# A change to a kernel

A Trainium2 kernel in raw Bass. Each change is traced through the code before it is run; then its result is given, and at the end why.

## The inputs

From the reference program:

~~~python
kernel_name = 'mk_gnn_preln_d2_gnn_r32_1e99b1'
~~~

The reference program's inputs, by name, type and shape:

~~~text
x: float32 [50000, 128]
src: int32 [25000]
dst: int32 [25000]
L0_gnn_W0: float32 [128, 128]
L0_gnn_b0: float32 [128]
L0_gnn_cw0: float32 [4]
L0_gnn_cb0: float32 [1]
L0_gnn_a0: float32 [1]
L0_gnn_g0: float32 [128]
L0_gnn_be0: float32 [128]
L0_gnn_blank0: float32 [128]
L0_gnn_W1: float32 [128, 128]
L0_gnn_b1: float32 [128]
L0_gnn_cw1: float32 [4]
L0_gnn_cb1: float32 [1]
L0_gnn_a1: float32 [1]
L0_gnn_g1: float32 [128]
L0_gnn_be1: float32 [128]
L0_gnn_blank1: float32 [128]
L1_gnn_W_msg: float32 [128, 128]
L1_gnn_b_msg: float32 [128]
L1_gnn_W_ih: float32 [384, 128]
L1_gnn_W_hh: float32 [384, 128]
L1_gnn_b_ih: float32 [384]
L1_gnn_b_hh: float32 [384]
~~~

## The kernel

This version passes the check below. Parts that the changes do not touch are left out, as marked.

~~~python
from contextlib import ExitStack
import concourse.bass as bass
from concourse import mybir
F32 = mybir.dt.float32
BF16 = mybir.dt.bfloat16
I32 = mybir.dt.int32
ALU = mybir.AluOpType
ACT = mybir.ActivationFunctionType
AX = mybir.AxisListType
P = 128
N, D, E = 50000, 128, 25000
LO, HI = 128, 392
NPAD = LO * HI
EC = 196
EPAD = P * EC
EREM = E - (P - 1) * EC
RT = 8
NCH = NPAD // (P * RT)
LASTP = (N - (NCH - 1) * P * RT) // RT
EQ = EC // NCH
# ... lines 21 to 51 left out
def chunk_loop(eng, body, n=NCH, steps=None, per=0, peel=2):
    for i in range(peel):
        body(i, i % 2, i // 2)
    def both(k):
        body(2 * k + peel, 0, k + peel // 2)
        body(2 * k + peel + 1, 1, k + peel // 2)
    engine_loop(eng, (n - peel) // 2, both, steps, 2 * per)
    if n % 2:
        body(n - 1, 0, n // 2)
def two_halves(eng, first, second, half=EPAD // CW, tail=0):
    for c in range(3):
        first(c, c % 2, c // 2)
    def a(k):
        first(2 * k + 3, 1, k + 1)
        first(2 * k + 4, 0, k + 2)
    engine_loop(eng, half // 2 - 1, a)
    second(half, 1, half // 2)
    def b(k):
        second(2 * k + half + 1, 0, k + (half + 1) // 2)
        second(2 * k + half + 2, 1, k + (half + 1) // 2)
    engine_loop(eng, (half - tail) // 2, b)
    for c in range(2 * half - tail, 2 * half):
        second(c, c % 2, c // 2)
def behind(par, use, lag):
    return (par - lag) % 2, use - (lag + 1 - par) // 2
# ... lines 77 to 83 stand in the diff
    def pb(name, shape, dt=F32, c=ctx):
        return c.enter_context(nc.psum_tensor(name, shape, dt))
    def sem(name):
        return ctx.enter_context(nc.semaphore(name))
    def dram(name, shape, dt=F32):
        return nc.dram_tensor(name, shape, dt).ap()
    h_tab = [dram("h0_tab", (NPAD, D)), dram("h1_tab", (NPAD, D))]
    o_tab = [dram("o0_tab", (NPAD, D)), dram("o1_tab", (NPAD, D))]
    x2_tab = dram("x2_tab", (NPAD, IDW))
    ht_tab = dram("ht_tab", (D, NPAD))
    msg_tab = [dram("msg0_tab", (NPAD, D)), dram("msg1_tab", (NPAD, D))]
    node_tab = dram("node_tab", (NPAD, 2), I32)
    sort_tab = dram("sort_tab", (EPAD, 2), I32)
    with ctx:
        ident = sb("ident", [P, P])
        identb = sb("identb", [P, P], BF16)
        ones = sb("ones", [P, P])
        ones_last = sb("ones_last", [P, P])
        later = sb("later", [P, P])
# ... lines 103 to 133 left out
        with c1:
# ... lines 135 to 147 left out
            def _(sp):
                sp.wait_ge(s_ms, 2)
                m = (P - 1) * EC
                for t, s, o in ((edge_src, src, 0), (edge_dst, dst, 1)):
# ... lines 152 to 157 left out
                loads.append(sp.dma_start(edge_dst[1:P, 0:1], dst[0:m].rearrange("(p j) -> p j", j=EC)[:, EC - 1:EC],
                                          allow_slow_non_contiguous=True))
                for i in range(2):
                    W, b, cw, cb, a, g, be, bl = conv[i]
# ... lines 162 to 218 left out
                for i in range(2):
                    st.mark(nc.vector.tensor_tensor(blank_p[i][:], pbl[i][:], bb[i][:], ALU.add))
                st.wait()
                for i in range(2):
                    st.mark(nc.vector.tensor_scalar(blank_o[i][:], blank_p[i][:], cwb[i][:, 0:1], cbb[i][:, 0:1],
                                                    ALU.mult, ALU.add))
                for m in range(1, 4):
                    st.wait()
                    for i in range(2):
                        st.mark(nc.vector.scalar_tensor_tensor(blank_o[i][:], blank_p[i][:], cwb[i][:, m:m + 1],
                                                               blank_o[i][:], ALU.mult, ALU.add))
                st.wait()
                for i in range(2):
                    st.mark(nc.vector.tensor_copy(filled[i][:].rearrange("p (t f) -> p t f", f=D),
                                                  blank_o[i][:].unsqueeze(1).to_broadcast([P, RT, D])))
                st.wait()
            @block.tensor
            def _(pe):
# ... lines 237 to 244 stand in the diff
        s_pad = sem("s2_pad")
        s_stat = sem("s2_stat")
        s_root = sem("s2_root")
        s_cols = sem("s2_cols")
        s_rows = sem("s2_rows")
        s_hout = [sem("s2_h0"), sem("s2_h1")]
        s_dv2 = sem("s2_dve")
        s_tick = sem("s2_tick")
        s_all = sem("s2_allsrc")
        s_dig = sem("s2_digits")
        s_stage = sem("s2_stage")
        s_low = sem("s2_low")
        s_hot = sem("s2_hot")
        s_hotT = sem("s2_hotT")
        s_hotc = sem("s2_hotc")
        s_cnt = sem("s2_cnt")
        s_run = sem("s2_run")
        s_look = sem("s2_look")
        s_red = sem("s2_red")
        cnt_lo = sb("cnt_lo", [P, EQ, HI])
        c2 = ExitStack()
        with c2:
# ... lines 267 to 277 left out
            hot_lo = sb("hot_lo", [P, 2, EQ, P], BF16, c2)
            hot_hi = sb("hot_hi", [P, 2, EQ, HI], BF16, c2)
            dig = sb("dig", [P, 2, EQ], F32, c2)
# ... lines 281 to 283 left out
            before = sb("before", [P, EC], F32, c2)
            sums = sb("sums", [P, 2, EQ], F32, c2)
# ... lines 286 to 289 left out
            psL = [pb(f"psL{i}", [P, HI], F32, c2) for i in range(EQ)]
            block = c2.enter_context(nc.Block())
            DV = 2 * RT + 4 + EQ
            @block.sync
            def _(sp):
                sp.wait_ge(s_pad, 1)
                sp.dma_start(allsrc[:, 0:E], src.partition_broadcast(P)).then_inc(s_all, 16)
                xf = x[0:(NCH - 1) * P * RT, :].rearrange("(c p t) f -> c p t f", p=P, t=RT)
# ... lines 298 to 305 left out
                chunk_loop(sp, load, NCH - 1)
                sp.wait_ge(s_xfree[0], NCH // 2 + 1)
                sp.wait_ge(s_pad, 2)
                sp.dma_start(xb[0][0:LASTP], x[(NCH - 1) * P * RT:N, :].rearrange("(p t) f -> p t f", t=RT)
                             ).then_inc(s_xin[0], 16)
                for q in range(2):
                    sp.dma_start(of[q][NCH - 1], filled[q][:]).then_inc(s_fill, 16)
                sp.wait_ge(s_fill, 16 * 2 * NCH)
            @block.gpsimd
            def _(pool):
                nc.gpsimd.memset(allsrc[:, E:EPAD], NPAD).then_inc(s_pad, 1)
                pool.wait_ge(s_dig, 1)
                pool.sem_inc(s_tick, 1)
                def chunk(i, par, use):
                    pool.wait_ge(s_red, EQ * i)
                    pool.sem_inc(s_tick, 1)
                    nc.gpsimd.tensor_copy(dig[:, par, :], hif[:, bass.ds(EQ * i, EQ)]).then_inc(s_stage, 1)
                    pool.wait_ge(s_stage, i + 1)
                    pool.sem_inc(s_tick, 1)
# ... lines 325 to 334 stand in the diff
                ev = allsrc[:, :].rearrange("p (q j) -> p q j", j=EC)
                st.mark(nc.vector.memset(cnt_lo[:, 0], 0.0))
                st.mark(nc.vector.tensor_copy(srcf[:], edge_src[:, 0:EC]))
                st.mark(nc.vector.tensor_scalar(tmpi[:], edge_src[:, 0:EC], LO - 1, None, ALU.bitwise_and))
                st.wait()
                st.mark(nc.vector.tensor_copy(lof[:], tmpi[:]))
                st.wait()
                st.mark(nc.vector.tensor_scalar(tmpi[:], edge_src[:, 0:EC], 7, None, ALU.logical_shift_right))
                st.wait()
                st.mark(nc.vector.tensor_copy(hif[:], tmpi[:]))
                st.mark(nc.vector.tensor_scalar(earlier[:], iota_w[:, 0:P], iota_p[:, 0:1], None, ALU.is_lt))
                st.wait()
                dve.sem_inc(s_dig, 1)
                dve.sem_inc(s_run, 1)
                dve.sem_inc(s_red, EQ)
                dve.wait_ge(s_all, 16)
                def reduce(i, par):
                    for q in range(EQ):
                        dve.wait_ge(s_look, EQ * i + q + 1)
                        dve.wait_ge(s_red, EQ * i + q + EQ - 1)
                        nc.vector.tensor_tensor_reduce(
                            out=junk2[:, q % 2], in0=psL[q][:], in1=hot_hi[:, par, q, :], scale=1.0, scalar=0.0,
                            op0=ALU.mult, op1=ALU.add, accum_out=sums[:, 0, q:q + 1]).then_inc(s_red, 1)
# ... lines 358 to 365 stand in the diff
                                                ).then_inc(s_low, 1)
                    dve.wait_ge(s_xin[par], 16 * (use + 1))
                    for t in range(RT):
                        st.mark(nc.vector.bn_stats(stats[:, t, :], xb[par][:, t, :]))
                    for q in range(EQ):
                        if q >= 2:
                            dve.wait_ge(s_dv2, st.here() - 1)
                        st.mark(nc.vector.scalar_tensor_tensor(
                            junk[:, q % 2], ev[:, :, bass.ds(EQ * i + q, 1)].rearrange("p q j -> p (q j)"),
                            srcf[:, bass.ds(EQ * i + q, 1)], earlier[:], ALU.is_equal, ALU.mult,
                            accum_out=sums[:, 1, q:q + 1]))
                    dve.wait_ge(s_dv2, st.here() - EQ)
                    dve.sem_inc(s_tick, 1)
                    for t in range(RT):
                        st.mark(nc.vector.bn_aggr(mv[:, par, t, :], stats[:, t, :]))
# ... lines 381 to 386 stand in the diff
                    st.mark(nc.vector.scalar_tensor_tensor(cols[:, par, 1, :], mv[:, par, :, 0], -1.0,
                                                           cols[:, par, 0, :], ALU.mult, ALU.mult))
                    st.wait()
                    dve.sem_inc(s_cols, 1)
                chunk_loop(dve, chunk, NCH, st, DV)
                reduce(NCH - 2, 1)
                st.wait()
                reduce(NCH - 1, 0)
                st.wait()
                st.mark(nc.vector.tensor_tensor(occ[:], within[:], before[:], ALU.add))
                st.wait()
            @block.tensor
            def _(pe):
                def column(j, q, par, start=False):
                    pe.wait_ge(s_low, j + 1)
                    pe.wait_ge(s_hot, j + 1)
                    pe.wait_ge(s_hotc, j)
                    nc.tensor.transpose(psT[:], hot_lo[:, par, q, :], identb[:]).then_inc(s_hotT, 1)
                    pe.wait_ge(s_run, j + 1)
                    nc.tensor.matmul(psC[:], hot_lo[:, par, q, :], hot_hi[:, par, q, :], start=start, stop=True,
                                     skip_group_check=True).then_inc(s_cnt, 1)
                    if not start:
                        look_up(j - 1, (q - 1) % EQ)
# ... lines 410 to 414 left out
                def chunk(i, par, use):
                    for q in range(EQ):
                        column(EQ * i + q, q, par, isinstance(i, int) and i == q == 0)
                chunk_loop(pe, chunk)
                look_up(EC - 1, EQ - 1)
            @block.scalar
            def _(act):
# ... lines 422 to 424 left out
                def column(j, q):
                    act.wait_ge(s_hotT, j + 1)
                    nc.scalar.activation(hotT[:, q % 2, :], psT[:], ACT.Copy).then_inc(s_hotc, 1)
                    act.wait_ge(s_cnt, j + 1)
                    nc.scalar.activation(cnt_lo[:, (q + 1) % EQ, :], psC[:], ACT.Copy).then_inc(s_run, 1)
                def chunk(i, par, use):
                    act.wait_ge(s_stat, i + 1)
                    nc.scalar.activation(root[:, par], mv[:, par, :, 1], ACT.Sqrt, bias=epsc[:, 0:1]
                                         ).then_inc(s_root, 1)
                    if not isinstance(i, int) or i:
                        for q in range(EQ):
                            column(EQ * (i - 1) + q, q)
                    act.wait_ge(s_cols, i + 1)
                    need(act, s_hout[par], 16 * use)
                    for t in range(RT):
                        nc.scalar.activation(hb[par][:, t, :], xb[par][:, t, :], ACT.Relu,
                                             bias=cols[:, par, 1, t:t + 1], scale=cols[:, par, 0, t:t + 1]
                                             ).then_inc(s_rows, 1)
                    act.wait_ge(s_rows, RT * (i + 1))
                    act.sem_inc(s_xfree[par], 1)
                    act.dma_start(hf[bass.ds(i, 1)].rearrange("c p n -> (c p) n"),
                                  hb[par][:].rearrange("p t f -> p (t f)")).then_inc(s_hout[par], 16)
                chunk_loop(act, chunk)
                for q in range(EQ):
# ... lines 449 to 456 stand in the diff
        node_look = sb("node_look", [P, HI, 2], I32)
        pay0 = sb("pay0", [P, EC, 2], I32)
        c3 = ExitStack()
        with c3:
            has = sb("has", [P, HI], F32, c3)
            ones_w = sb("ones_w", [P, HI], F32, c3)
            upto_hi = sb("upto_hi", [P, 2, HI], F32, c3)
            rank = sb("rank", [P, 2, HI], F32, c3)
            late = sb("late", [P, HI], F32, c3)
            ps = [pb(f"ps3_{i}", [P, HI], F32, c3) for i in range(4)]
            block = c3.enter_context(nc.Block())
            @block.vector
            def _(dve):
                st = Steps(dve, s_dv3)
                st.mark(nc.vector.tensor_scalar(has[:], cnt_lo[:, 0], 0.0, None, ALU.is_gt))
                st.mark(nc.vector.memset(ones_w[:], 1.0))
                st.mark(nc.vector.memset(pay0[:, :, 0], 0))
                st.mark(nc.vector.memset(pay0[:, :, 1], -FAR))
                st.mark(nc.vector.tensor_scalar(late[:], iota_w[:], float(LO), iota_p[:, 0:1], ALU.mult, ALU.add))
# ... lines 476 to 496 left out
                st.wait()
                st.mark(nc.vector.tensor_scalar(rank[:, 1], rank[:, 1], float(EPAD), None, ALU.add))
                st.wait()
                st.mark(nc.vector.tensor_tensor(rank[:, 1], rank[:, 1], late[:], ALU.add))
                st.wait()
                st.mark(nc.vector.tensor_copy(node_look[:, :, 0], rank[:, 0]))
                st.mark(nc.vector.tensor_copy(node_look[:, :, 1], rank[:, 1]))
                st.mark(nc.vector.tensor_copy(node_pos[:], rank[:, 1]))
                st.wait()
            @block.tensor
            def _(pe):
                pe.wait_ge(s_dv3, 1)
                for q, m in enumerate((cnt_lo[:, 0], has[:])):
                    nc.tensor.matmul(ps[2 * q][:], ones[:], m, start=True, stop=True).then_inc(s_pe3, 1)
                    nc.tensor.matmul(ps[2 * q + 1][:], later[:], m, start=True, stop=True).then_inc(s_pe3, 1)
            @block.sync
            def _(sp):
                sp.wait_ge(s_dv3, 5)
                sp.dma_start(sort_tab.rearrange("(p j) w -> p j w", j=EC), pay0[:]).then_inc(s_out3, 16)
# ... lines 516 to 523 stand in the diff
            s_tk = sem(name + "_tk")
            ib = sb(name + "_ib", [P, 2, JG], I32, cbuf)
            rb = sb(name + "_rb", [P, 2, JG, 2], I32, cbuf)
            st = Steps(pool, s_cp)
            def group(i, par, use):
                pool.wait_ge(s_dma[par], 16 * JG * use)
                if not scatter:
                    take(i - 2, par)
                st.mark(nc.gpsimd.tensor_copy(ib[:, par], idx[:, bass.ds(JG * i, JG)]))
                if scatter:
                    st.mark(nc.gpsimd.tensor_copy(rb[:, par], cols[:, bass.ds(JG * i, JG), :]))
                st.wait()
                pool.sem_inc(s_tk, 1)
                issue(par)
            def take(i, par):
                st.mark(nc.gpsimd.tensor_copy(cols[:, bass.ds(JG * i, JG), :], rb[:, par]))
                st.wait()
            def issue(par):
                for q in range(JG):
# ... lines 543 to 565 left out
        def convolve(layer):
# ... lines 567 to 579 left out
            with c:
# ... lines 581 to 594 left out
                def _(pool):
# ... lines 596 to 610 left out
                    def scatter(i, par, use):
                        need(pool, s_sc[par], 16 * JG * use)
# ... lines 613 to 621 left out
                    def group(i, par, use):
                        gather(i, par)
                        if not isinstance(i, int) or i:
                            scatter(i - 1, 1 - par, use + par - 1)
                    chunk_loop(pool, group, NG, st, 2)
# ... lines 627 to 630 left out
                def _(act):
                    act.sem_inc(s_halo, 2)
                    bl = blank_p[layer][:].unsqueeze(1)
                    def group(i, par, use):
# ... lines 635 to 641 left out
                        if not isinstance(i, int) or i:
# ... lines 643 to 646 left out
                    chunk_loop(act, group, NG)
                @block.vector
                def _(dve):
# ... lines 650 to 654 left out
                    def group(i, par, use):
# ... lines 656 to 669 left out
                        need(dve, s_sc[par], 16 * JG * use)
# ... lines 671 to 693 left out
                    chunk_loop(dve, group, NG, st, group_marks)
        def statistics(layer, pool_work=None):
# ... lines 696 to 704 left out
            with c:
# ... lines 706 to 717 left out
                def _(sp):
# ... lines 719 to 723 left out
                    chunk_loop(sp, load)
# ... lines 725 to 729 left out
                def _(dve):
                    st = Steps(dve, s_dv)
                    def chunk(i, par, use):
                        dve.wait_ge(s_in[par], 32 * (use + 1))
                        nc.vector.scalar_tensor_tensor(ob[par][:], hb[par][:], ab[layer][:, 0:1], ob[par][:],
                                                       ALU.mult, ALU.add).then_inc(s_u, 1)
                    chunk_loop(dve, chunk)
                    dve.wait_ge(s_pe, NCH)
# ... lines 738 to 759 left out
                def _(act):
                    def chunk(i, par, use):
                        act.wait_ge(s_u, i + 1)
                        act.wait_ge(s_fr[par], use + 1)
                        nc.scalar.activation(sq[par][:], ob[par][:], ACT.Square).then_inc(s_q, 1)
                    chunk_loop(act, chunk)
# ... lines 766 to 768 left out
                def _(pe):
                    for par in range(2):
                        pe.sem_inc(s_fr[par], 1)
                    def chunk(i, par, use):
                        first, last = (isinstance(i, int) and i == v for v in (0, NCH - 1))
                        w = ones_last if last else ones
                        for t, s, ps in ((ob, s_u, psU), (sq, s_q, psQ)):
                            pe.wait_ge(s, i + 1)
                            for q in range(2):
                                ins = nc.tensor.matmul(ps[:], w[:], t[par][:, 512 * q:512 * (q + 1)],
                                                       start=first and q == 0, stop=last and q == 1,
                                                       skip_group_check=True)
                        ins.then_inc(s_pe, 1)
                        pe.wait_ge(s_pe, i + 1)
                        pe.sem_inc(s_fr[par], 1)
                    chunk_loop(pe, chunk)
        bn_s = [sb(f"bn_s{i}", [P, D]) for i in range(2)]
        bn_t = [sb(f"bn_t{i}", [P, D]) for i in range(2)]
        def apply0(pool_work):
# ... lines 788 to 792 left out
            with c:
# ... lines 794 to 798 left out
                def _(sp):
                    def load(i, par, use):
                        need(sp, s_out[par], 16 * use)
# ... lines 802 to 804 left out
                    chunk_loop(sp, load)
# ... lines 806 to 809 left out
                def _(act):
# ... lines 811 to 814 left out
                    chunk_loop(act, store)
                    act.wait_ge(s_out[0], 16 * (NCH // 2 + 1))
                    act.wait_ge(s_out[1], 16 * (NCH // 2))
                @block.vector
                def _(dve):
# ... lines 820 to 822 left out
                    def chunk(i, par, use):
                        dve.wait_ge(s_in[par], 32 * (use + 1))
                        normalise(nc, st, hb[par], ob[par][:], ab[0], sc, sh)
                        st.wait()
                        dve.sem_inc(s_r, 1)
                    chunk_loop(dve, chunk, NCH, st, 4)
        def apply1():
# ... lines 830 to 836 left out
            s_pad = sem("a1_pad")
            c = ExitStack()
            with c:
# ... lines 840 to 847 left out
                m = (NCH - 1) * P * RT
# ... lines 849 to 852 left out
                def _(sp):
                    def load(i, par, use):
                        last = isinstance(i, int) and i == NCH - 1
# ... lines 856 to 859 left out
                        if last:
                            sp.wait_ge(s_pad, 1)
# ... lines 862 to 864 left out
                    chunk_loop(sp, load)
                @block.vector
                def _(dve):
# ... lines 868 to 876 left out
                    def chunk(i, par, use):
                        last = isinstance(i, int) and i == NCH - 1
                        dve.wait_ge(s_in[par], 48 * (use + 1) + (16 if last else 0))
                        normalise(nc, st, hb[par], ob[par][:], ab[1], sc, sh)
                        need(dve, s_out[par], 16 * RT * use)
                        st.mark(nc.vector.tensor_copy(rb[par][:, :, D].bitcast(I32), number[:]))
                        st.wait()
                        st.mark(nc.vector.tensor_scalar(number[:], number[:], float(P * RT), None, ALU.add))
                        st.wait()
                        st.mark(nc.vector.tensor_tensor(rb[par][:, :, 0:D], ob[par][:], xb[par][:], ALU.add))
                        st.wait()
                        dve.sem_inc(s_r, 1)
                        dve.sem_inc(s_free, 1)
                    chunk_loop(dve, chunk, NCH, st, 7)
                @block.gpsimd
                def _(pool):
                    st = Steps(pool, s_cp)
                    def chunk(i, par, use):
                        if isinstance(i, int) and i == NCH - 1:
                            pool.wait_ge(s_free, NCH - 2 + 1)
                            nc.gpsimd.memset(xb[0][:], 0.0).then_inc(s_pad, 1)
                        need(pool, s_out[par], 16 * RT * use)
                        st.mark(nc.gpsimd.tensor_copy(pi[:, par], node_pos[:, bass.ds(RT * i, RT)]))
                        st.wait()
                        pool.wait_ge(s_r, i + 1)
                        pool.sem_inc(s_tk, 1)
                        for t in range(RT):
                            pool.indirect_dma_start(x2_tab, bass.IndirectOffsetOnAxis(ap=pi[:, par, t:t + 1], axis=0),
                                                    rb[par][:, t, :], None).then_inc(s_out[par], 16)
                    chunk_loop(pool, chunk, NCH, st, 1)
# ... lines 907 to 920 stand in the diff
            pf = sb("pf", [P, EC], F32, c4)
            pi4 = sb("pi4", [P, EC], I32, c4)
            pj4 = sb("pj4", [P, EC], I32, c4)
            pg = sb("pg", [P, EC], F32, c4)
            ph = sb("ph", [P, EC], F32, c4)
            block = c4.enter_context(nc.Block())
            @block.vector
            def _(dve):
                st = Steps(dve, s_dv4)
                def do(ins):
                    st.mark(ins)
                    st.wait()
                do(nc.vector.tensor_copy(pf[:], look[:, :, 0]))
                do(nc.vector.tensor_tensor(pf[:], pf[:], occ[:], ALU.add))
                do(nc.vector.tensor_copy(pi4[:], pf[:]))
                do(nc.vector.tensor_scalar(pj4[:], pi4[:], P - 1, None, ALU.bitwise_and))
                do(nc.vector.tensor_copy(pg[:], pj4[:]))
                do(nc.vector.tensor_scalar(pj4[:], pi4[:], 7, None, ALU.logical_shift_right))
                do(nc.vector.tensor_copy(ph[:], pj4[:]))
                do(nc.vector.scalar_tensor_tensor(pf[:], pg[:], float(EC), ph[:], ALU.mult, ALU.add))
                do(nc.vector.tensor_copy(pg[:], edge_src[:, 0:EC]))
                do(nc.vector.tensor_scalar(pg[:], pg[:], float(NPAD), None, ALU.is_ge))
                do(nc.vector.scalar_tensor_tensor(sort_at[:], pg[:], float(FAR), pf[:], ALU.mult, ALU.add))
                do(nc.vector.tensor_copy(pair[:, :, 0], pair[:, :, 1]))
# ... lines 945 to 955 stand in the diff
        wmsg = sb("wmsg", [P, D])
        bmsg = sb("bmsg", [P, D])
        bih = sb("bih", [P, 3])
        bhh = sb("bhh", [P, 3])
        brz = sb("brz", [P, 2])
        agg = sb("agg", [P, EPAD + CW])
        sorted_ = sb("sorted", [P, EC, 2], I32)
        base = sb("base", [1, EC], I32)
        lrank = sb("lrank", [P, EC])
        srow = sb("srow", [P, EC], I32)
        s_hst = [sem("g_hst0"), sem("g_hst1")]
        s_mst = [sem("g_mst0"), sem("g_mst1")]
        NPC = NPAD // CW
        NB = NPC // 2
        FIRST = [NB - NB // 2, NB // 2]
        TPC = CW // P
        x2v = x2_tab.rearrange("(c p t) w -> c p t w", p=P, t=TPC)
        htv = ht_tab.rearrange("f (c n) -> f c n", n=CW)
        msgv = [t.rearrange("(c p t) f -> c p (t f)", p=P, t=TPC) for t in msg_tab]
# ... lines 975 to 989 left out
        with c5:
# ... lines 991 to 1004 left out
            def _(sp):
# ... lines 1006 to 1012 left out
                def chunk(i, par, use):
                    need(sp, s_relu, 2 * TPC * (i - 1))
                    sp.dma_start(xb[par][:], x2v[bass.ds(2 * i, 2)].rearrange("c p t w -> p c t w")
                                 ).then_inc(s_xin[par], 16)
                    if not isinstance(i, int) or i >= 2:
                        store_h(i - 2, par)
                    if not isinstance(i, int) or i >= 3:
                        store_m(i - 3, 1 - par)
# ... lines 1021 to 1027 left out
                chunk_loop(sp, chunk, NB, peel=4)
# ... lines 1029 to 1040 left out
            def _(dve):
# ... lines 1042 to 1054 left out
                def evacuate(i, par, use, h):
                    dve.wait_ge(s_pm, 2 * i + h + 1)
                    need(dve, s_mst[par], 16 * use)
                    nc.vector.tensor_tensor(mb[par][:, h], psM[h][:], bmsg[:].unsqueeze(1).to_broadcast([P, TPC, D]),
                                            ALU.add).then_inc(s_me, 1)
                def chunk(i, par, use):
                    dve.wait_ge(s_xin[par], 16 * (use + 1))
                    for t in range(2 * TPC):
                        st.mark(nc.vector.bn_stats(stats[:, t, :], xb[par][:, t // TPC, t % TPC, 0:D]))
                    st.wait()
                    dve.sem_inc(s_tk, 1)
                    for t in range(2 * TPC):
                        st.mark(nc.vector.bn_aggr(mv[:, par, t, :], stats[:, t, :]))
                    st.wait()
                    dve.sem_inc(s_stat, 1)
                    dve.wait_ge(s_root, i + 1)
                    st.mark(nc.vector.reciprocal(cols[:, par, 0, :], root[:, par, :]))
                    st.wait()
                    st.mark(nc.vector.scalar_tensor_tensor(cols[:, par, 1, :], mv[:, par, :, 0], -1.0,
                                                           cols[:, par, 0, :], ALU.mult, ALU.mult))
                    st.wait()
                    dve.sem_inc(s_cols, 1)
                    if not isinstance(i, int) or i >= 2:
                        for h in range(2):
                            evacuate(i - 2, *behind(par, use, 2), h)
                chunk_loop(dve, chunk, NB, st, 4 * TPC + 2)
# ... lines 1081 to 1084 left out
            def _(act):
                def copy_state(i, par, use, h):
                    act.wait_ge(s_tr, TPC * (2 * i + h + 1))
                    need(act, s_hst[par], 16 * use)
                    need(act, s_pm, 2 * i + h - 3)
                    nc.scalar.activation(hT[par][:, h].rearrange("f (p t) -> f t p", t=TPC), psT[h][:], ACT.Copy
                                         ).then_inc(s_hT, 1)
                def chunk(i, par, use):
                    act.wait_ge(s_stat, i + 1)
                    nc.scalar.activation(root[:, par], mv[:, par, :, 1], ACT.Sqrt, bias=epsc[:, 0:1]
                                         ).then_inc(s_root, 1)
                    if not isinstance(i, int) or i >= 1:
                        for h in range(2):
                            copy_state(i - 1, *behind(par, use, 1), h)
                    act.wait_ge(s_cols, i + 1)
                    need(act, s_tr, 2 * TPC * (i - 1))
                    for t in range(2 * TPC):
                        nc.scalar.activation(rb[par][:, t // TPC, t % TPC, :], xb[par][:, t // TPC, t % TPC, 0:D],
                                             ACT.Relu, bias=cols[:, par, 1, t:t + 1], scale=cols[:, par, 0, t:t + 1]
                                             ).then_inc(s_relu, 1)
                chunk_loop(act, chunk, NB, peel=4)
# ... lines 1106 to 1108 left out
            def _(pe):
                pe.wait_ge(s_srt, 1)
                nc.tensor.matmul(psR[:], row0[:], rankf[:], start=True, stop=True).then_inc(s_srt, 1)
                pe.wait_ge(s_w, 16 * 7)
                def messages(i, par, h):
                    pe.wait_ge(s_hT, 2 * i + h + 1)
                    need(pe, s_me, 2 * i + h - 1)
                    for t in range(TPC):
                        ins = nc.tensor.matmul(psM[h][:, t, :], hT[par][:, h, t:CW:TPC], wmsg[:], start=True, stop=True)
                    ins.then_inc(s_pm, 1)
                def chunk(i, par, use):
                    for h in range(2):
                        pe.wait_ge(s_relu, TPC * (2 * i + h + 1))
                        need(pe, s_hT, 2 * i + h - 1)
                        for t in range(TPC):
                            nc.tensor.transpose(psT[h][:, t, :], rb[par][:, h, t, :], ident[:]).then_inc(s_tr, 1)
                    if not isinstance(i, int) or i >= 1:
                        for h in range(2):
                            messages(i - 1, 1 - par, h)
# ... lines 1128 to 1135 stand in the diff
        s_g = [sem("r_g0"), sem("r_g1")]
        s_ib = sem("r_ib")
        s_clr = sem("r_clear")
        s_hn, s_pr, s_pz, s_pi = sem("r_hn"), sem("r_pr"), sem("r_pz"), sem("r_pi")
        s_r, s_z, s_n = sem("r_r"), sem("r_z"), sem("r_n")
        s_t1, s_t2 = sem("r_t1"), sem("r_t2")
        s_d1, s_d2, s_h = sem("r_d1"), sem("r_d2"), sem("r_h")
        s_di = sem("r_dist")
        s_sb, s_sel, s_ev = sem("r_sb"), sem("r_sel"), sem("r_ev")
        s_pm, s_me = sem("r_pm"), sem("r_me")
        s_x2 = [sem("r_x0"), sem("r_x1")]
        s_fin = [sem("r_fin0"), sem("r_fin1")]
        s_tk = sem("r_tick")
        c6 = ExitStack()
        with c6:
            hin = [sb(f"r_hin{i}", [P, CW], F32, c6) for i in range(2)]
            hnew = [sb(f"r_hnew{i}", [P, CW], F32, c6) for i in range(2)]
            rs = [sb(f"r_r{i}", [P, CW], F32, c6) for i in range(2)]
            zs = [sb(f"r_z{i}", [P, CW], F32, c6) for i in range(2)]
# ... lines 1155 to 1178 left out
            def _(sp):
                def step(s, src_m, dst_m, last):
# ... lines 1181 to 1188 left out
                    def load_x2(c, par, use):
                        need(sp, s_fin[par], 16 * TPC * use)
                        sp.dma_start(x2b[par][:], x2v[bass.ds(c, 1)].rearrange("c p t w -> (c p) t w")
                                     ).then_inc(s_x2[par], 16)
                    def chunk(c, par, use):
                        sp.wait_ge(s_d1, done + c + 1)
                        sp.sem_inc(s_tk, 1)
                        if not isinstance(c, int) or c < NPC - 2:
                            load(c + 2, par)
                        if not last:
                            sp.wait_ge(s_h, done + c + 3)
                            sp.dma_start(htv[:, bass.ds(c, 1), :].rearrange("f c n -> f (c n)"), hnew[par][:]
                                         ).then_inc(s_hst[par], 16)
                        if not isinstance(c, int) or c >= 1:
                            if not last:
                                store_m(c - 1, 1 - par)
                            elif not isinstance(c, int) or c < NPC - 1:
                                load_x2(c + 1, *behind(par, use, -1))
# ... lines 1207 to 1211 left out
                    two_halves(sp, chunk, chunk, tail=2)
# ... lines 1213 to 1219 left out
            def _(pool):
# ... lines 1221 to 1223 left out
                def step(s, src_m, dst_m, last):
# ... lines 1225 to 1247 left out
                    def first(c, par, use):
                        gather(c, par)
                        if last and not (isinstance(c, int) and c < 2):
# ... lines 1251 to 1264 left out
            def _(pe):
                def step(s, src_m, dst_m, last):
# ... lines 1267 to 1301 left out
                    def first(c, par, use):
                        gates(c, par, use, False)
                        if not (isinstance(c, int) and c == 0):
                            finish(c - 1, 1 - par)
                        tiles(c, par, use)
                    def second(c, par, use):
                        if isinstance(c, int) and c == HALF:
# ... lines 1309 to 1315 left out
            def _(act):
                act.sem_inc(s_r, 1)
                act.sem_inc(s_z, 1)
                def step(s, src_m, dst_m, last):
# ... lines 1320 to 1328 left out
                    def chunk(c, par, edges):
                        if not edges:
                            select(c)
                        act.wait_ge(s_pr, done + c + 1)
                        nc.scalar.activation(rs[par][:], psR[:], ACT.Sigmoid, bias=brz[:, 0:1]).then_inc(s_r, 1)
                        act.wait_ge(s_pz, done + c + 1)
                        act.wait_ge(s_d2, done + c)
                        nc.scalar.activation(zs[par][:], psZ[:], ACT.Sigmoid, bias=brz[:, 1:2]).then_inc(s_z, 1)
                        act.wait_ge(s_h, done + c + 1)
                        if edges:
                            act.wait_ge(s_t2, HALF * s + c - HALF + 2)
                        else:
                            act.wait_ge(s_t1, done + c + 3)
                        nc.scalar.activation(ns[par][:], ts[par][:], ACT.Tanh, bias=bih[:, 2:3]).then_inc(s_n, 1)
                    two_halves(act, lambda c, par, use: chunk(c, par, False), lambda c, par, use: chunk(c, par, True))
                steps(act, step)
            @block.vector
            def _(dve):
# ... lines 1347 to 1354 left out
                def step(s, src_m, dst_m, last):
# ... lines 1356 to 1368 left out
                    def evacuate(c, par, use):
                        dve.wait_ge(s_pm, done + c + 1)
                        if last:
                            dve.wait_ge(s_x2[par], 16 * (use + 1))
                            need(dve, s_fin[par], 16 * TPC * use)
# ... lines 1374 to 1403 left out
                    def first(c, par, use):
                        if isinstance(c, int) and c == 0:
# ... lines 1406 to 1408 left out
                        if isinstance(c, int) and c == 1:
                            dve.wait_ge(s_clr, chunks + 1)
                        update(c - 1, *behind(par, use, 1), (lambda: add(c - 1, 0, at), lambda: add(c - 1, 1, at)))
                        if not isinstance(c, int) or c >= 2:
# ... lines 1413 to 1416 left out
                    def second(c, par, use):
                        if isinstance(c, int) and c == HALF:
# ... lines 1419 to 1440 left out
_CONV = ["W", "b", "cw", "cb", "a", "g", "be", "blank"]
_GRU = ["W_msg", "b_msg", "W_ih", "W_hh", "b_ih", "b_hh"]
def kernel(**inputs):
# ... lines 1444 to 1454 left out
    x, src, dst = given("x"), given("src"), given("dst")
    conv = [[given(f"L0_gnn_{p}{i}", p == "W") for p in _CONV] for i in range(2)]
    gru = [given(f"L1_gnn_{p}", p.startswith("W_")) for p in _GRU]
    out = nc.dram_tensor("out_0_dram", (N, D), F32, kind="ExternalOutput").ap()
    build(nc, x, src, dst, conv, gru, out)
    r = _run(nc, [arrays], core_ids=[0])
    return r.results[0]["out_0_dram"]
~~~

## The check

Each version is built for the chip and then run in the instruction-level simulator with its race detector on. The run must end, and the outputs must be finite and agree with the reference within bounds. A version can fail by a data race, a semaphore race, a deadlock, NaN or inf, wrong values, a read of memory that it has not written, or a refusal by the build. The simulator fills memory that was never written with NaN and refuses most reads of bytes that still belong to an earlier tile.

## Change 1, to the kernel above

~~~diff
--- before.py
+++ after.py
@@ -77,7 +77,7 @@
 def need(eng, sem, value):
     if not (isinstance(value, int) and value <= 0):
         eng.wait_ge(sem, value)
-def build(nc, x, src, dst, conv, gru, out, upto=99):
+def build(nc, x, src, dst, conv, gru, out):
     ctx = ExitStack()
     def sb(name, shape, dt=F32, c=ctx):
         return c.enter_context(nc.sbuf_tensor(name, shape, dt))
@@ -237,8 +237,6 @@
                 pe.wait_ge(s_dv, 11)
                 for i in range(2):
                     nc.tensor.matmul(pbl[i][:], blw[i][:], wt[i][:], start=True, stop=True).then_inc(s_pe, 1)
-        if upto <= 1:
-            return
         s_fill = sem("s2_fill")
         s_xin = [sem("s2_x0"), sem("s2_x1")]
         s_xfree = [sem("s2_xf0"), sem("s2_xf1")]
@@ -325,10 +323,12 @@
                     for q in range(EQ):
                         nc.gpsimd.tensor_scalar(hot_hi[:, par, q, :], iota_w[:], dig[:, par, q:q + 1], None,
                                                 ALU.is_equal).then_inc(s_hot, 1)
-                chunk_loop(pool, chunk)
-                pool.wait_ge(s_hot, EC)
+                chunk_loop(pool, chunk, NCH - 1)
+                pool.wait_ge(s_hot, EC - EQ)
                 pool.wait_ge(s_xfree[0], NCH // 2 + 1)
                 nc.gpsimd.memset(xb[0][96:P], 0.0).then_inc(s_pad, 1)
+                pool.wait_ge(s_pad, 2)
+                chunk(NCH - 1, 0, NCH // 2)
             @block.vector
             def _(dve):
                 st = Steps(dve, s_dv2)
@@ -358,8 +358,7 @@
                     dve.wait_ge(s_red, EQ * i + 2 * EQ)
                     st.mark(nc.vector.tensor_copy(before[:, bass.ds(EQ * i, EQ)], sums[:, 0, :]))
                 def chunk(i, par, use):
-                    if not isinstance(i, int) or i >= 2:
-                        reduce(i - 2, par)
+                    need(dve, s_cnt, EQ * (i - 1))
                     for q in range(EQ):
                         nc.vector.tensor_scalar(hot_lo[:, par, q, :], iota_w[:, 0:P],
                                                 lof[:, bass.ds(EQ * i + q, 1)], None, ALU.is_equal
@@ -381,6 +380,8 @@
                     st.wait()
                     dve.sem_inc(s_stat, 1)
                     st.mark(nc.vector.tensor_copy(within[:, bass.ds(EQ * i, EQ)], sums[:, 1, :]))
+                    if not isinstance(i, int) or i >= 2:
+                        reduce(i - 2, par)
                     dve.wait_ge(s_root, i + 1)
                     st.mark(nc.vector.reciprocal(cols[:, par, 0, :], root[:, par, :]))
                     st.wait()
@@ -449,8 +450,6 @@
                     column(EQ * (NCH - 1) + q, q)
                 act.wait_ge(s_hout[0], 16 * (NCH // 2 + 1))
                 act.wait_ge(s_hout[1], 16 * (NCH // 2))
-        if upto <= 2:
-            return
         s_dv3 = sem("s3_dve")
         s_pe3 = sem("s3_pe")
         s_out3 = sem("s3_out")
@@ -516,8 +515,6 @@
                 sp.wait_ge(s_dv3, 22)
                 sp.dma_start(node_tab.rearrange("(p j) w -> p j w", j=HI), node_look[:]).then_inc(s_out3, 16)
                 sp.wait_ge(s_out3, 32)
-        if upto <= 3:
-            return
         def pool_columns(pool, name, cbuf, table, idx, cols, scatter):
             s_cp = sem(name + "_cp")
             s_dma = [sem(name + "_d0"), sem(name + "_d1")]
@@ -907,14 +904,8 @@
                     pool.wait_ge(s_out[0], 16 * RT * (NCH // 2 + 1))
                     pool.wait_ge(s_out[1], 16 * RT * (NCH // 2))
         convolve(0)
-        if upto <= 4:
-            return
         statistics(0, lambda pool, c: pool_columns(pool, "lks", c, node_tab, src_at, look, False))
-        if upto <= 5:
-            return
         apply0(lambda pool, c: pool_columns(pool, "lkd", c, node_tab, dst_at, pair, False))
-        if upto <= 6:
-            return
         s_dv4 = sem("s4_dve")
         c4 = ExitStack()
         with c4:
@@ -945,11 +936,7 @@
                 do(nc.vector.tensor_copy(pair[:, :, 1], look[:, :, 1]))
         convolve(1)
         statistics(1, lambda pool, c: pool_columns(pool, "srt", c, sort_tab, sort_at, pair, True))
-        if upto <= 7:
-            return
         apply1()
-        if upto <= 8:
-            return
         W_msg, b_msg, W_ih, W_hh, b_ih, b_hh = gru
         wih = sb("wih", [P, 3 * D])
         whh = sb("whh", [P, 3 * D])
@@ -1128,8 +1115,6 @@
                 chunk_loop(pe, chunk, NB)
                 for h in range(2):
                     messages(NB - 1, 0, h)
-        if upto <= 9:
-            return
         HALF = NPC // 2
         TQ = EC // HALF
         s_hin = [sem("r_hin0"), sem("r_hin1")]
~~~

### Trace

1. The diff, in order.
   - `build` loses the `upto` parameter, and every `if upto <= k: return` goes.
   - Pool, stage 2: `chunk_loop(pool, chunk, NCH - 1)`, a wait on `s_hot` for `EC - EQ`, the memset of `xb[0][96:P]`, a new `pool.wait_ge(s_pad, 2)`, then `chunk(NCH - 1, 0, NCH // 2)`. It touches `dig`, `hot_hi`, `s_hot`, `s_stage`, `s_red` and `s_pad`.
   - Vector `chunk`: `reduce(i - 2, par)` leaves the head, and `need(dve, s_cnt, EQ * (i - 1))` stands there before the `hot_lo` writes.
   - Vector `chunk`: `reduce(i - 2, par)` reappears after `s_stat` and the `within` copy, before the wait on `s_root`. It touches `psL`, `hot_hi`, `sums[:, 0]`, `junk2`, `before` and `s_red`.

2. Constants: NPAD = 50176, NCH = 49, EC = 196, EQ = 4, LASTP = 106. The default `upto=99` never returned early, and `kernel` calls `build(nc, x, src, dst, conv, gru, out)` without it. Those removals change nothing that is emitted.

3. Pool loop count. With n = 49 the loop ran (49 - 2) // 2 = 23 double trips and then `body(48, 0, 24)`. With n = 48 it runs 46 // 2 = 23 double trips and no tail, so chunks 0 to 47 are covered. The explicit `chunk(48, 0, 24)` has the same arguments as the old tail. `s_hot` after chunk 47 is 4 * 48 = 192 = EC - EQ, so the new wait can be met. `s_stage` reaches 49 in the last chunk, as `pool.wait_ge(s_stage, i + 1)` asks.

4. Does `hot_lo[:, par]` get overwritten while PE still reads it? The removed head call waited on `s_look` for chunk i - 2. Now `need` waits for `s_cnt` at 4 * (i - 1).
   - i = 0 gives -4 and i = 1 gives 0: both skipped, and both are first uses of their half.
   - i = 2 gives 4: columns 0 to 3, exactly chunk 0, have their count matmul done.
   - i = 20 gives 76: chunks 0 to 18. i = 48 gives 188: chunks 0 to 46.

   Each column issues the transpose of `hot_lo` before the matmul that increments `s_cnt`, and the Trainium skill (TensorE page) states that matmuls start and complete in program order, a transpose being a matmul in transpose mode. `look_up(j - 1, (q - 1) % EQ)` takes no parity, though its body is left out; it runs after the next column. It has no parity argument with which to index `hot_lo[:, par]`. The `s_cnt` wait replaces what the removal took away.

5. Can pool overwrite `hot_hi[:, par]` while the later reduce reads it? Pool chunk i waits `s_red >= 4 * i`. `s_red` starts at 4 through `dve.sem_inc(s_red, EQ)` and stands at 4 + 4 * (k + 1) after reduce(k). Chunk 2 needs 8, which is reduce(0); chunk 20 needs 80, reduce(18); chunk 48 needs 192, reduce(46). The reader of the same half is always finished first, and that reader had waited on `s_look`, later in PE order than the count matmul. The counter follows the reduce wherever it stands.

6. Does the moved reduce race on `sums`, `junk2` or `before`? In chunk i it writes `sums[:, 0]`, while the `within` copy just ahead reads `sums[:, 1]`, disjoint columns. The earlier reader of `sums[:, 0]` is the `before` copy of chunk i - 1, followed there by `st.wait()` after the reciprocal. `junk2[:, q % 2]` is guarded by `s_red >= 4i + q + 3`, leaving at most one earlier reduce in flight. The copy to `before` waits `s_red >= 4i + 8`. The Trainium skill (VectorE page) warns that a same-engine read after write needs a semaphore, and this wait supplies it.

7. Do the `Steps` counts still fit? Marks per steady chunk: 8 bn_stats, 4 scalar_tensor_tensor, 8 bn_aggr, 1 `within`, 1 `before`, 1 reciprocal, 1 cols = 24. DV = 16 + 4 + 4 = 24. The relative expressions `st.here() - 1` and `st.here() - EQ` sit before the moved mark, and everything marked earlier was waited for at the end of the previous chunk. Consistent.

8. Steady-state deadlock. Vector chunk i waits for `s_cnt` = 4(i - 1), the columns of chunk i - 2.
   - Those need `s_hot` of chunk i - 2, which needs reduce(i - 4), long done.
   - `s_run` and `s_hotc` come from scalar columns in scalar chunk i - 1, gated by `s_stat` of chunk i - 1, posted in the previous vector chunk.
   - `look_up` must wait before rewriting `psL[q]`; its body is left out. If it waits for the reduce of column j - 4, look-ups ahead of the last chunk i - 2 column need reduce(i - 3), done in vector chunk i - 1.

   Then reduce(i - 2) needs look-ups to column 4(i - 2) + 3, issued with column 4(i - 1). That needs `s_low` and `s_hot` of chunk i - 1 (reduce(i - 3), done) and `s_run` through scalar chunk i - 1. Scalar posts `s_root` before its columns, so the later `s_root` wait is free. No cycle.

9. The tail is the sharpest place. SP loads the last x block only after `s_pad` = 2. Vector chunk 48 waits for that load before `s_stat`, and reduce(46) now comes after it. If pool chunk 48 still preceded the memset, it would wait for `s_red` 192, that is reduce(46): a cycle. In the changed order the memset waits only for `s_hot` 192 and `s_xfree[0]` 25. Chunk 47's pool work needs reduce(45), in vector chunk 47, which needs no padding. `s_xfree[0]` gets 24 posts from scalar chunks 0 to 46, and the old SP wait for the same 25 shows one initial post in left-out lines. So the memset proceeds, SP loads, vector posts `s_stat` 49, and reduce(46) reads look-ups issued by column 188, whose `hot_hi` is ready. `s_red` reaches 192 and pool chunk 48 runs. Columns 192 to 195 and the reduces of 47 and 48 follow.

10. Does the memset hit live `xb[0]`? `s_xfree[0]` 25 means scalar chunk 46 has finished its rows, after `s_cols` and hence after bn_stats. SP's overlap on partitions 96 to 105 waits for `s_pad` 2. Only pool increments `s_pad`, so neither that wait nor pool's new one is ambiguous. `s_cnt` has only PE as a visible incrementer.

11. PSUM: the later reduce holds `psL[q]` longer. PE's rewrite for chunk i - 1 needs reduce(i - 2); the guard likely belongs to the left-out look-up lines and follows `s_red`, not the reduce's place. The final `s_hot` 196 wait is gone, but PE column 195 itself waits for `s_hot` 196 before anything reads that data.

12. Weighing: no fault was met. The riskiest new access is the vector write of `hot_lo` ahead of the reduce, closed by `need(dve, s_cnt, EQ * (i - 1))`. The tail cycle that the move would create is avoided by the memset preceding pool chunk 48. The remaining doubt lies in the left-out look-up body. The forecast is a pass.

Verdict before the run: it passes the check (chance of passing: 92 in 100).

### Result

The version passed the check.

## Why change 1 passed

A near version deadlocked:

~~~text
DeadlockException: Deadlock detected!
simulate(): machine quiescent with 30 timeline(s) still parked — deadlock:
  core 0 I-1138: parked on SemWait { wait: SyncWait { sync_type: semaphore, id: 111, ant_name: Some("s2_stat"), wait_mode: sem_ge_imm, wait_value: Some(49), wait_reg: None }, receive_overhead_ns: 8 }
  core 0 I-220: parked on SemWait { wait: SyncWait { sync_type: semaphore, id: 110, ant_name: Some("s2_pad"), wait_mode: sem_ge_imm, wait_value: Some(2), wait_reg: None }, receive_overhead_ns: 0 }
[cut]
~~~

From that version to this one (the hunks that bear on the fault; 7 others are left out):

~~~diff
--- before.py
+++ after.py
@@ -326,8 +324,10 @@
                         nc.gpsimd.tensor_scalar(hot_hi[:, par, q, :], iota_w[:], dig[:, par, q:q + 1], None,
                                                 ALU.is_equal).then_inc(s_hot, 1)
-                chunk_loop(pool, chunk)
-                pool.wait_ge(s_hot, EC)
+                chunk_loop(pool, chunk, NCH - 1)
+                pool.wait_ge(s_hot, EC - EQ)
                 pool.wait_ge(s_xfree[0], NCH // 2 + 1)
                 nc.gpsimd.memset(xb[0][96:P], 0.0).then_inc(s_pad, 1)
+                pool.wait_ge(s_pad, 2)
+                chunk(NCH - 1, 0, NCH // 2)
             @block.vector
             def _(dve):
~~~

The easiest break is the tail. `reduce(i - 2, par)` now stands after `s_stat` in the vector chunk, so reduce(46) follows the wait for the last block of `x`. SP loads that block only after `sp.wait_ge(s_pad, 2)`. The padding memset must therefore not depend on reduce(46). Pool's `chunk_loop(pool, chunk, NCH - 1)` ends at chunk 47, and the memset waits only for `s_hot` 192 and `s_xfree[0]` 25. `chunk(NCH - 1, 0, NCH // 2)` comes after it.

The near version kept `chunk_loop(pool, chunk)` and `pool.wait_ge(s_hot, EC)` before the memset. Pool chunk 48 waits for `s_red` at 4 * 48 = 192, which needs reduce(46). That reduce sits in vector chunk 48 behind the `xb[0]` load, the load behind `s_pad` 2, and `s_pad` 2 behind pool chunk 48. The message shows the waits on `s2_pad` 2 and on `s2_stat` 49, likely SP and ScalarE. The pool and vector waits fall in the cut part or are inferred. The rule comes from the code: each queue meets its own waits in program order.

The early `hot_lo` write is kept right by `need(dve, s_cnt, EQ * (i - 1))`.

The trace in hindsight. The forecast was right. Step 9 decided it: it named the cycle that pool chunk 48 ahead of the memset would make, and the near version's run shows that deadlock. Recounted: `s_red` is 4 + 4 * 47 = 192 after reduce(46), 24 even chunks from 0 to 46 post `s_xfree[0]`, and the vector marks are 24 = `DV`. Steps 4, 8 and 11 lean on the left-out `look_up` body, and step 9 infers one initial `s_xfree[0]` post from the passing SP wait. The pass settles those doubts for the simulator; on a chip this is not run.

To carry over. When a semaphore-posting step is moved behind a wait in one engine's loop, walk the last trip round all engines, and check that whatever releases that wait, such as a padding memset, is issued ahead of any work that waits for the moved step.
